# Low-half weight work split by pass between GpSimd and VectorE, with the MLP epilogue moved to ScalarE and the semaphores regrouped

A Trainium2 kernel in raw Bass, reviewed for correctness before it was run.

## The reference

~~~python
import numpy as np
import jax
import jax.numpy as jnp
def _softmax(x, axis=-1):
    return jax.nn.softmax(x, axis=axis)
def _gelu(x):
    return jax.nn.gelu(x, approximate=True)
def _silu(x):
    return jax.nn.silu(x)
def _sigmoid(x):
    return jax.nn.sigmoid(x)
def _layernorm(x, axis=-1, eps=1e-05):
    m = jnp.mean(x, axis=axis, keepdims=True)
    v = jnp.var(x, axis=axis, keepdims=True)
    return (x - m) / jnp.sqrt(v + eps)
def _scatter_add(tgt, idx, src, axis=0):
    return tgt.at[idx].add(src)
def _segment_sum(src, seg, n):
    return jax.ops.segment_sum(src, seg, n)
kernel_name = 'mk_dlrm_tower_d1_rec_r8_e760a1'
def setup_inputs(seed: int=0):
    np.random.seed(seed)
    _w = jnp.asarray
    def _rec_inputs():
        import jax
        import jax.numpy as jnp
        _tk = jax.random.key(seed)
        dense_ctx = jax.random.normal(jax.random.fold_in(_tk, 190), (1024, 16), jnp.float32)
        ids = jnp.stack([jax.random.randint(jax.random.fold_in(_tk, 200 + f), (1024,), 0, v, jnp.int32) for f, v in enumerate([1000, 1000, 1000, 12500, 125000, 1250, 1250, 1000, 1250, 1250, 1250, 12500, 1250, 125000, 12500, 12500, 12500, 1250, 1250, 1000, 1250, 12500, 1000, 1250, 1000, 1250, 12500, 125000, 1000, 1250, 1250, 1250])], axis=1)
        tbl_0 = 0.05 * jax.random.normal(jax.random.fold_in(_tk, 500 + 0), (1000, 64), jnp.float32)
        tbl_1 = 0.05 * jax.random.normal(jax.random.fold_in(_tk, 500 + 1), (1000, 64), jnp.float32)
        tbl_2 = 0.05 * jax.random.normal(jax.random.fold_in(_tk, 500 + 2), (1000, 64), jnp.float32)
        tbl_3 = 0.05 * jax.random.normal(jax.random.fold_in(_tk, 500 + 3), (12500, 64), jnp.float32)
        tbl_4 = 0.05 * jax.random.normal(jax.random.fold_in(_tk, 500 + 4), (125000, 64), jnp.float32)
        tbl_5 = 0.05 * jax.random.normal(jax.random.fold_in(_tk, 500 + 5), (1250, 64), jnp.float32)
        tbl_6 = 0.05 * jax.random.normal(jax.random.fold_in(_tk, 500 + 6), (1250, 64), jnp.float32)
        tbl_7 = 0.05 * jax.random.normal(jax.random.fold_in(_tk, 500 + 7), (1000, 64), jnp.float32)
        tbl_8 = 0.05 * jax.random.normal(jax.random.fold_in(_tk, 500 + 8), (1250, 64), jnp.float32)
        tbl_9 = 0.05 * jax.random.normal(jax.random.fold_in(_tk, 500 + 9), (1250, 64), jnp.float32)
        tbl_10 = 0.05 * jax.random.normal(jax.random.fold_in(_tk, 500 + 10), (1250, 64), jnp.float32)
        tbl_11 = 0.05 * jax.random.normal(jax.random.fold_in(_tk, 500 + 11), (12500, 64), jnp.float32)
        tbl_12 = 0.05 * jax.random.normal(jax.random.fold_in(_tk, 500 + 12), (1250, 64), jnp.float32)
        tbl_13 = 0.05 * jax.random.normal(jax.random.fold_in(_tk, 500 + 13), (125000, 64), jnp.float32)
        tbl_14 = 0.05 * jax.random.normal(jax.random.fold_in(_tk, 500 + 14), (12500, 64), jnp.float32)
        tbl_15 = 0.05 * jax.random.normal(jax.random.fold_in(_tk, 500 + 15), (12500, 64), jnp.float32)
        tbl_16 = 0.05 * jax.random.normal(jax.random.fold_in(_tk, 500 + 16), (12500, 64), jnp.float32)
        tbl_17 = 0.05 * jax.random.normal(jax.random.fold_in(_tk, 500 + 17), (1250, 64), jnp.float32)
        tbl_18 = 0.05 * jax.random.normal(jax.random.fold_in(_tk, 500 + 18), (1250, 64), jnp.float32)
        tbl_19 = 0.05 * jax.random.normal(jax.random.fold_in(_tk, 500 + 19), (1000, 64), jnp.float32)
        tbl_20 = 0.05 * jax.random.normal(jax.random.fold_in(_tk, 500 + 20), (1250, 64), jnp.float32)
        tbl_21 = 0.05 * jax.random.normal(jax.random.fold_in(_tk, 500 + 21), (12500, 64), jnp.float32)
        tbl_22 = 0.05 * jax.random.normal(jax.random.fold_in(_tk, 500 + 22), (1000, 64), jnp.float32)
        tbl_23 = 0.05 * jax.random.normal(jax.random.fold_in(_tk, 500 + 23), (1250, 64), jnp.float32)
        tbl_24 = 0.05 * jax.random.normal(jax.random.fold_in(_tk, 500 + 24), (1000, 64), jnp.float32)
        tbl_25 = 0.05 * jax.random.normal(jax.random.fold_in(_tk, 500 + 25), (1250, 64), jnp.float32)
        tbl_26 = 0.05 * jax.random.normal(jax.random.fold_in(_tk, 500 + 26), (12500, 64), jnp.float32)
        tbl_27 = 0.05 * jax.random.normal(jax.random.fold_in(_tk, 500 + 27), (125000, 64), jnp.float32)
        tbl_28 = 0.05 * jax.random.normal(jax.random.fold_in(_tk, 500 + 28), (1000, 64), jnp.float32)
        tbl_29 = 0.05 * jax.random.normal(jax.random.fold_in(_tk, 500 + 29), (1250, 64), jnp.float32)
        tbl_30 = 0.05 * jax.random.normal(jax.random.fold_in(_tk, 500 + 30), (1250, 64), jnp.float32)
        tbl_31 = 0.05 * jax.random.normal(jax.random.fold_in(_tk, 500 + 31), (1250, 64), jnp.float32)
        _rk = jax.random.fold_in(_tk, 7)
        W_top1 = 0.0441942 * jax.random.normal(jax.random.fold_in(_tk, 801), (512, 512), jnp.float32)
        W_top2 = 0.0441942 * jax.random.normal(jax.random.fold_in(_tk, 802), (512, 256), jnp.float32)
        W_top3 = 0.0625 * jax.random.normal(jax.random.fold_in(_tk, 803), (256, 1), jnp.float32)
        b_top1 = jnp.zeros((512,), jnp.float32)
        b_top2 = jnp.zeros((256,), jnp.float32)
        return (dense_ctx, ids, tbl_0, tbl_1, tbl_2, tbl_3, tbl_4, tbl_5, tbl_6, tbl_7, tbl_8, tbl_9, tbl_10, tbl_11, tbl_12, tbl_13, tbl_14, tbl_15, tbl_16, tbl_17, tbl_18, tbl_19, tbl_20, tbl_21, tbl_22, tbl_23, tbl_24, tbl_25, tbl_26, tbl_27, tbl_28, tbl_29, tbl_30, tbl_31, W_top1, b_top1, W_top2, b_top2, W_top3)
    dense_ctx, ids, tbl_0, tbl_1, tbl_2, tbl_3, tbl_4, tbl_5, tbl_6, tbl_7, tbl_8, tbl_9, tbl_10, tbl_11, tbl_12, tbl_13, tbl_14, tbl_15, tbl_16, tbl_17, tbl_18, tbl_19, tbl_20, tbl_21, tbl_22, tbl_23, tbl_24, tbl_25, tbl_26, tbl_27, tbl_28, tbl_29, tbl_30, tbl_31, W_top1, b_top1, W_top2, b_top2, W_top3 = _rec_inputs()
    def _L0_rec_setup():
        import jax, jax.numpy as jnp
        import numpy as np
        FIELDS = 32
        EMBED = 64
        BATCH = 1024
        PAIR = FIELDS * (FIELDS - 1) // 2
        def _pair_ids(fields):
            pairs = np.array([(i, j) for i in range(fields - 1) for j in range(i + 1, fields)], dtype=np.int32)
            return (jnp.asarray(pairs[:, 0]), jnp.asarray(pairs[:, 1]))
        key = jax.random.key(seed)
        k1, k2 = jax.random.split(key)
        inputs = jax.random.normal(k1, (BATCH, FIELDS, EMBED), dtype=jnp.float32)
        w = 0.05 * jax.random.normal(k2, (PAIR, EMBED, EMBED), dtype=jnp.float32)
        return {'inputs': inputs, 'w': w}
    _L0_rec_all = _L0_rec_setup()
    _L0_rec_in = {k: v for k, v in _L0_rec_all.items() if k in ('w',)}
    del _L0_rec_all
    return {'dense_ctx': dense_ctx, 'ids': ids, 'tbl_0': tbl_0, 'tbl_1': tbl_1, 'tbl_2': tbl_2, 'tbl_3': tbl_3, 'tbl_4': tbl_4, 'tbl_5': tbl_5, 'tbl_6': tbl_6, 'tbl_7': tbl_7, 'tbl_8': tbl_8, 'tbl_9': tbl_9, 'tbl_10': tbl_10, 'tbl_11': tbl_11, 'tbl_12': tbl_12, 'tbl_13': tbl_13, 'tbl_14': tbl_14, 'tbl_15': tbl_15, 'tbl_16': tbl_16, 'tbl_17': tbl_17, 'tbl_18': tbl_18, 'tbl_19': tbl_19, 'tbl_20': tbl_20, 'tbl_21': tbl_21, 'tbl_22': tbl_22, 'tbl_23': tbl_23, 'tbl_24': tbl_24, 'tbl_25': tbl_25, 'tbl_26': tbl_26, 'tbl_27': tbl_27, 'tbl_28': tbl_28, 'tbl_29': tbl_29, 'tbl_30': tbl_30, 'tbl_31': tbl_31, 'W_top1': W_top1, 'b_top1': b_top1, 'W_top2': W_top2, 'b_top2': b_top2, 'W_top3': W_top3, 'L0_rec_w': _L0_rec_in['w']}
def reference(dense_ctx, ids, tbl_0, tbl_1, tbl_2, tbl_3, tbl_4, tbl_5, tbl_6, tbl_7, tbl_8, tbl_9, tbl_10, tbl_11, tbl_12, tbl_13, tbl_14, tbl_15, tbl_16, tbl_17, tbl_18, tbl_19, tbl_20, tbl_21, tbl_22, tbl_23, tbl_24, tbl_25, tbl_26, tbl_27, tbl_28, tbl_29, tbl_30, tbl_31, W_top1, b_top1, W_top2, b_top2, W_top3, L0_rec_w):
    import jax
    import jax.numpy as jnp
    def _L0_rec_ref(inputs, w):
        import jax, jax.numpy as jnp
        import numpy as np
        FIELDS = 32
        EMBED = 64
        BATCH = 1024
        PAIR = FIELDS * (FIELDS - 1) // 2
        def _pair_ids(fields):
            pairs = np.array([(i, j) for i in range(fields - 1) for j in range(i + 1, fields)], dtype=np.int32)
            return (jnp.asarray(pairs[:, 0]), jnp.asarray(pairs[:, 1]))
        ids_x, ids_y = _pair_ids(FIELDS)
        p = inputs[:, ids_x, :]
        q = inputs[:, ids_y, :]
        pw = jnp.einsum('bpi,pij->bpj', p, w)
        out = jnp.einsum('bpj,bpj->bp', pw, q)
        return out
    e = jnp.stack([tbl_0[ids[:, 0]], tbl_1[ids[:, 1]], tbl_2[ids[:, 2]], tbl_3[ids[:, 3]], tbl_4[ids[:, 4]], tbl_5[ids[:, 5]], tbl_6[ids[:, 6]], tbl_7[ids[:, 7]], tbl_8[ids[:, 8]], tbl_9[ids[:, 9]], tbl_10[ids[:, 10]], tbl_11[ids[:, 11]], tbl_12[ids[:, 12]], tbl_13[ids[:, 13]], tbl_14[ids[:, 14]], tbl_15[ids[:, 15]], tbl_16[ids[:, 16]], tbl_17[ids[:, 17]], tbl_18[ids[:, 18]], tbl_19[ids[:, 19]], tbl_20[ids[:, 20]], tbl_21[ids[:, 21]], tbl_22[ids[:, 22]], tbl_23[ids[:, 23]], tbl_24[ids[:, 24]], tbl_25[ids[:, 25]], tbl_26[ids[:, 26]], tbl_27[ids[:, 27]], tbl_28[ids[:, 28]], tbl_29[ids[:, 29]], tbl_30[ids[:, 30]], tbl_31[ids[:, 31]]], axis=1)
    z = _L0_rec_ref(e, L0_rec_w)
    z = z.reshape(z.shape[0], -1)
    h = jnp.concatenate([z, dense_ctx], axis=1)
    h = jnp.maximum(h @ W_top1 + b_top1, 0.0)
    h = jnp.maximum(h @ W_top2 + b_top2, 0.0)
    y = h @ W_top3
    return y
_drawn_inputs = setup_inputs
def setup_inputs(seed=0):
    import zlib
    import numpy as np
    out = dict(_drawn_inputs(seed))
    spreads = {'b_top1': (0.0, 0.1), 'b_top2': (0.0, 0.1)}
    factors = {'tbl_0': 6.501,
     'tbl_1': 5.968,
     'tbl_2': 5.791,
     'tbl_3': 5.427,
     'tbl_4': 4.961,
     'tbl_5': 6.49,
     'tbl_6': 5.802,
     'tbl_7': 5.008,
     'tbl_8': 5.6,
     'tbl_9': 5.824,
     'tbl_10': 5.786,
     'tbl_11': 5.262,
     'tbl_12': 5.217,
     'tbl_13': 5.163,
     'tbl_14': 5.799,
     'tbl_15': 5.619,
     'tbl_16': 5.125,
     'tbl_17': 6.087,
     'tbl_18': 5.061,
     'tbl_19': 5.75,
     'tbl_20': 5.258,
     'tbl_21': 5.324,
     'tbl_22': 5.897,
     'tbl_23': 5.896,
     'tbl_24': 5.653,
     'tbl_25': 5.573,
     'tbl_26': 5.782,
     'tbl_27': 5.623,
     'tbl_28': 6.027,
     'tbl_29': 5.853,
     'tbl_30': 5.813,
     'tbl_31': 6.111}
    for name, (base, spread) in spreads.items():
        noise = np.random.default_rng([zlib.crc32(name.encode()), seed]).standard_normal(out[name].shape)
        drawn = base * np.exp(spread * noise) if base else spread * noise
        out[name] = jnp.asarray(drawn.astype(out[name].dtype))
    for name, factor in factors.items():
        out[name] = (out[name] * factor).astype(out[name].dtype)
    return out
~~~

## The kernel before

This version passed the check below.

~~~python
from contextlib import ExitStack
import concourse.bass as bass
from concourse import mybir
FIELDS, EMBED, BATCH, DENSE = 32, 64, 1024, 16
PAIRS = FIELDS * (FIELDS - 1) // 2
P = 128
COLS = 512
PASSES = BATCH // COLS
CHUNKS = COLS // P
COUPLES = FIELDS // 2
TILES = COUPLES * COUPLES
QUAD = 4
QUADS = TILES // QUAD
DUOS = TILES // 2
BLOCK = 16
BLOCKS = QUADS // BLOCK
H1, H2 = 512, 256
MLP_DUOS = 4
SLOTS = DUOS + MLP_DUOS
PS_BUFS = 3
W_RING = 4
S_RING = 4
Q_RING = 4
PROD_RING = 2
LOOKAHEAD = 2
AHEAD = 2
POOL_QUADS = [q for q in range(28, QUADS) if q % 2]
GATHERS_BETWEEN = 4
DVE_QUADS = QUADS - len(POOL_QUADS)
POOL_FROM = 0.8125
POOL_NEXT = 112
def tile_of(t):
    j = int(t ** 0.5 + 1e-9)
    return t - j * j, j
def first_duo(j):
    return j * j // 2
def couples_at(d):
    at = {j: max(0, first_duo(j) - LOOKAHEAD) for j in range(AHEAD, COUPLES)}
    for n in range(AHEAD):
        at[COUPLES + n] = DUOS - 4 * (AHEAD - n)
    return [j for j in at if at[j] == d]
def nth(h, n, per_pass):
    return h * per_pass + (per_pass + n)
def build(nc, out, ids, tables, wtiles, wtop1, btop1, wtop2, btop2, wtop3, dense_rows, eye, ones):
    f32, f32r, i32 = mybir.dt.float32, mybir.dt.float32r, mybir.dt.int32
    u32 = mybir.dt.uint32
    ALU = mybir.AluOpType
    ACT = mybir.ActivationFunctionType
    ctx = ExitStack()
    with ctx:
        def sb(name, shape, dt=f32):
            return ctx.enter_context(nc.sbuf_tensor(name, shape, dt))
        def ps(name, shape):
            return ctx.enter_context(nc.psum_tensor(name, shape, f32))
        def sem(name):
            return ctx.enter_context(nc.semaphore(name))
        rows = sb("rows", [P, COUPLES, CHUNKS, 2 * EMBED])
        xs = sb("xs", [P, FIELDS, COLS], f32r)
        qs = sb("qs", [P, Q_RING, COLS])
        wraw = sb("wraw", [P, W_RING, QUAD * P])
        whigh = sb("whigh", [P, S_RING, QUAD * P], f32r)
        wlow = sb("wlow", [P, S_RING, QUAD * P], f32r)
        prod = sb("prod", [P, PROD_RING * QUAD, COLS])
        zs = sb("zs", [P, BLOCKS, COLS])
        h1s = sb("h1s", [P, H1 // P, COLS])
        h2s = sb("h2s", [P, H2 // P, COLS])
        ys = sb("ys", [1, BATCH])
        wt1 = sb("wt1", [P, BLOCKS, H1])
        wt2 = sb("wt2", [P, H1 // P, H2])
        wt3 = sb("wt3", [P, H2 // P])
        b1 = sb("b1", [P, H1 // P])
        b2 = sb("b2", [P, H2 // P])
        idx = sb("idx", [P, PASSES * COUPLES * CHUNKS * 2], i32)
        ident = sb("ident", [P, P])
        window = sb("window", [P, 62])
        pbuf = ps("pbuf", [P, 2 * PS_BUFS, COLS])
        zacc = ps("zacc", [P, COLS])
        tps = ps("tps", [P, COLS])
        ids_loaded = sem("ids_loaded")
        consts_loaded = sem("consts_loaded")
        mlp_loaded = sem("mlp_loaded")
        gathered = [sem(f"gathered{j}") for j in range(COUPLES)]
        raw_loaded = [sem(f"raw_loaded{s}") for s in range(W_RING)]
        transposed = sem("transposed")
        x_high = sem("x_high")
        x_ready = sem("x_ready")
        w_high = sem("w_high")
        w_ready = sem("w_ready")
        w_ready_pool = sem("w_ready_pool")
        products = sem("products")
        drained = sem("drained")
        summed = sem("summed")
        z_ready = sem("z_ready")
        dense_loaded = sem("dense_loaded")
        y_stored = sem("y_stored")
        def wait_low(eng, h, q):
            past, of = divmod(q, QUADS)
            if of in POOL_QUADS:
                eng.wait_ge(w_ready_pool, nth(h, past * len(POOL_QUADS) + POOL_QUADS.index(of) + 1,
                                              len(POOL_QUADS)))
            else:
                n = sum(x not in POOL_QUADS for x in range(of + 1))
                eng.wait_ge(w_ready, nth(h, past * DVE_QUADS + n, DVE_QUADS))
        block = ctx.enter_context(nc.Block())
        @block.sync
        def _(sp):
            sp.dma_start(idx[:], ids).then_inc(ids_loaded, 16)
            def load_quad(q):
                for half in range(2):
                    sp.dma_start(wraw[EMBED * half:EMBED * (half + 1), q % W_RING, :],
                                 wtiles[q % QUADS]).then_inc(raw_loaded[q % W_RING], 16)
            for q in range(W_RING):
                load_quad(q)
            sp.dma_start(ident[:], eye).then_inc(consts_loaded, 16)
            sp.dma_start(window[:], ones).then_inc(consts_loaded, 16)
            with sp.Fori(0, PASSES) as h:
                for q in range(W_RING, QUADS + W_RING):
                    wait_low(sp, h, q - W_RING)
                    load_quad(q)
                    if q == 8:
                        sp.wait_ge(products, nth(h, DUOS + 2 - SLOTS, SLOTS))
                        sp.dma_start(zs[:], dense_rows[bass.ds(h, 1)].rearrange("o p b c -> (o p) b c")
                                     ).then_inc(dense_loaded, 16)
            sp.wait_ge(drained, SLOTS * (PASSES + 1))
            sp.dma_start(out, ys[:]).then_inc(y_stored, 16)
            sp.wait_ge(y_stored, 16)
        @block.gpsimd
        def _(pool):
            pool.sem_inc(w_ready_pool, len(POOL_QUADS))
            pool.wait_ge(ids_loaded, 16)
            def gather(h, j, c, f):
                if h and not c and not f:
                    pool.wait_ge(transposed, nth(h, j + 1 - COUPLES, COUPLES))
                n = ((h * COUPLES + j) * CHUNKS + c) * 2 + f
                pool.indirect_dma_start(
                    rows[:, j, c, f * EMBED:(f + 1) * EMBED], None, tables[2 * j + f],
                    bass.IndirectOffsetOnAxis(ap=idx[:, n:n + 1].bitcast(u32), axis=0),
                ).then_inc(gathered[j], 16)
            def low_halves_of_quad(h, q):
                pool.wait_ge(w_high, nth(h, q + 1, QUADS))
                nc.gpsimd.tensor_tensor(wlow[:, q % S_RING, :], wraw[:, q % W_RING, :],
                                        whigh[:, q % S_RING, :].bitcast(f32), ALU.subtract
                                        ).then_inc(w_ready_pool, 1)
            left = [(h, j, c, f) for h in range(PASSES) for j in range(COUPLES)
                    for c in range(CHUNKS) for f in range(2)]
            first = int(len(left) // PASSES * POOL_FROM)
            for g in left[:first]:
                gather(*g)
            left = left[first:]
            for h in range(PASSES):
                for q in POOL_QUADS:
                    low_halves_of_quad(h, q)
                    for g in left[:GATHERS_BETWEEN]:
                        gather(*g)
                    left = left[GATHERS_BETWEEN:]
                if h == 0:
                    n = max(0, int(POOL_NEXT) - (2 * COUPLES * CHUNKS * 2 - len(left) - COUPLES * CHUNKS * 2))
                    for g in left[:n]:
                        gather(*g)
                    left = left[n:]
            for g in left:
                gather(*g)
        @block.scalar
        def _(act):
            act.dma_start(wt1[:], wtop1).then_inc(mlp_loaded, 16)
            act.dma_start(wt2[:], wtop2).then_inc(mlp_loaded, 16)
            act.dma_start(wt3[:], wtop3).then_inc(mlp_loaded, 16)
            act.dma_start(b1[:], btop1).then_inc(mlp_loaded, 16)
            act.dma_start(b2[:], btop2).then_inc(mlp_loaded, 16)
            act.sem_inc(w_high, QUADS)
            act.sem_inc(x_high, COUPLES)
            def duos_before(n):
                return n if n > 0 else n - MLP_DUOS
            def high_halves_of_quad(h, q):
                slot = q % W_RING
                act.wait_ge(raw_loaded[slot], h * (32 * QUADS // W_RING) + 32 * (q // W_RING + 1))
                act.wait_ge(products, nth(h, duos_before(2 * (q - S_RING) + 2), SLOTS))
                nc.scalar.activation(whigh[:, q % S_RING, :], wraw[:, slot, :], ACT.Copy).then_inc(w_high, 1)
            def high_halves_of_couple(h, j):
                past, of = divmod(j, COUPLES)
                act.wait_ge(transposed, nth(h, j + 1, COUPLES))
                if j >= Q_RING:
                    act.wait_ge(drained, nth(h, first_duo(j - Q_RING + 1) + 1, SLOTS))
                else:
                    act.wait_ge(drained, nth(h, 0, SLOTS))
                nc.scalar.activation(qs[:, j % Q_RING, :], tps[:], ACT.Copy)
                last = ((COUPLES - 1) ** 2 + min(2 * of + 1, 2 * COUPLES - 2)) // 2 + 1
                act.wait_ge(products, nth(h, last + (past - 1) * SLOTS, SLOTS))
                for f in range(2):
                    a = EMBED * f
                    done = nc.scalar.activation(xs[a:a + EMBED, 2 * of + f, :], tps[a:a + EMBED, :], ACT.Copy)
                done.then_inc(x_high, 1)
            for q in range(S_RING - 1):
                high_halves_of_quad(0, q)
            for j in range(AHEAD):
                high_halves_of_couple(0, j)
            high_halves_of_quad(0, S_RING - 1)
            with act.Fori(0, PASSES) as h:
                for q in range(S_RING, QUADS + S_RING):
                    for d in (2 * (q - S_RING), 2 * (q - S_RING) + 1):
                        for j in couples_at(d):
                            high_halves_of_couple(h, j)
                    high_halves_of_quad(h, q)
        @block.vector
        def _(dve):
            dve.sem_inc(x_ready, COUPLES)
            dve.sem_inc(w_ready, DVE_QUADS)
            dve.sem_inc(drained, SLOTS)
            dve.sem_inc(z_ready, BLOCKS)
            def low_halves_of_quad(h, q):
                dve.wait_ge(w_high, nth(h, q + 1, QUADS))
                nc.vector.tensor_tensor(wlow[:, q % S_RING, :], wraw[:, q % W_RING, :],
                                        whigh[:, q % S_RING, :].bitcast(f32), ALU.subtract).then_inc(w_ready, 1)
            def low_halves_of_couple(h, j):
                dve.wait_ge(x_high, nth(h, j + 1, COUPLES))
                for f in range(2):
                    a, b = EMBED * f, EMBED * (1 - f)
                    i = (2 * j + f) % FIELDS
                    done = nc.vector.tensor_tensor(xs[b:b + EMBED, i, :], tps[a:a + EMBED, :],
                                                   xs[a:a + EMBED, i, :].bitcast(f32), ALU.subtract)
                done.then_inc(x_ready, 1)
            def multiply_duo(h, d):
                dve.wait_ge(products, nth(h, d + 1, SLOTS))
                dve.wait_ge(summed, nth(h, d // 2 + 1 - PROD_RING, QUADS))
                at, to = d % PS_BUFS * 2, d % (2 * PROD_RING) * 2
                ja, jb = tile_of(2 * d)[1] % Q_RING, tile_of(2 * d + 1)[1] % Q_RING
                if ja == jb:
                    q = qs[:, ja:ja + 1, :].to_broadcast([P, 2, COLS])
                    nc.vector.tensor_tensor(prod[:, to:to + 2, :], pbuf[:, at:at + 2, :], q,
                                            ALU.mult).then_inc(drained, 1)
                else:
                    nc.vector.tensor_tensor(prod[:, to, :], pbuf[:, at, :], qs[:, ja, :], ALU.mult)
                    nc.vector.tensor_tensor(prod[:, to + 1, :], pbuf[:, at + 1, :], qs[:, jb, :],
                                            ALU.mult).then_inc(drained, 1)
            def keep_block(h, b):
                dve.wait_ge(summed, nth(h, BLOCK * (b + 1), QUADS))
                if b == 0:
                    dve.wait_ge(dense_loaded, h * 16 + 16)
                nc.vector.tensor_tensor(zs[:, b, :], zacc[:], zs[:, b, :], ALU.add).then_inc(z_ready, 1)
            def relu_duo(h, n, to, bias):
                dve.wait_ge(products, nth(h, DUOS + n + 1, SLOTS))
                for m in range(2):
                    at = (DUOS + n) % PS_BUFS * 2 + m
                    done = nc.vector.tensor_scalar(to[:, m, :], pbuf[:, at, :], bias[:, m:m + 1], 0.0,
                                                   ALU.add, ALU.max)
                done.then_inc(drained, 1)
            low_halves_of_quad(0, 0)
            for j in range(AHEAD):
                low_halves_of_couple(0, j)
            for q in range(1, S_RING):
                low_halves_of_quad(0, q)
            with dve.Fori(0, PASSES) as h:
                for d in range(DUOS):
                    q = d // 2
                    for j in couples_at(d - 1) + (couples_at(0) if d == 0 else []) if d != 1 else []:
                        low_halves_of_couple(h, j)
                    multiply_duo(h, d)
                    if d % 2 == 0 and q > 0 and (q + S_RING - 1) % QUADS not in POOL_QUADS:
                        low_halves_of_quad(h, q + S_RING - 1)
                    if d % 2 and q and q % BLOCK == 0:
                        keep_block(h, q // BLOCK - 1)
                low_halves_of_quad(h, QUADS + S_RING - 1)
                dve.wait_ge(mlp_loaded, 5 * 16)
                keep_block(h, BLOCKS - 1)
                relu_duo(h, 0, h1s[:, 0:2, :], b1[:, 0:2])
                relu_duo(h, 1, h1s[:, 2:4, :], b1[:, 2:4])
                relu_duo(h, 2, h2s, b2)
                dve.wait_ge(products, nth(h, SLOTS, SLOTS))
                nc.vector.tensor_copy(ys[:, bass.ds(h * COLS, COLS)], pbuf[0:1, (SLOTS - 1) % PS_BUFS * 2, :]).then_inc(drained, 1)
        @block.tensor
        def _(pe):
            pe.sem_inc(transposed, COUPLES)
            pe.sem_inc(products, SLOTS)
            pe.sem_inc(summed, QUADS)
            pe.wait_ge(consts_loaded, 2 * 16)
            def transpose_couple(h, j):
                gathers = 16 * 2 * CHUNKS
                if j < COUPLES:
                    pe.wait_ge(gathered[j], (h + 1) * gathers)
                else:
                    assert PASSES == 2
                    pe.wait_ge(gathered[j % COUPLES], PASSES * gathers)
                pe.wait_ge(x_ready, nth(h, j, COUPLES))
                for c in range(CHUNKS):
                    done = nc.tensor.transpose(tps[:, c * P:(c + 1) * P], rows[:, j % COUPLES, c, :], ident[:])
                done.then_inc(transposed, 1)
            def products_of_duo(h, d):
                if d % 2 == 0:
                    wait_low(pe, h, d // 2)
                pe.wait_ge(drained, nth(h, d + 1 - PS_BUFS, SLOTS))
                for t in range(2 * d, 2 * d + 2):
                    i, j = tile_of(t)
                    if i == 2 * j:
                        pe.wait_ge(x_ready, nth(h, j + 1, COUPLES))
                    at = slice(t % QUAD * P, (t % QUAD + 1) * P)
                    to = pbuf[:, d % PS_BUFS * 2 + t % 2, :]
                    nc.tensor.matmul(to, whigh[:, t // QUAD % S_RING, at], xs[:, i, :], start=True, stop=False)
                    done = nc.tensor.matmul(to, wlow[:, t // QUAD % S_RING, at], xs[:, i, :],
                                            start=False, stop=True)
                done.then_inc(products, 1)
            def sum_quad(h, q):
                pe.wait_ge(drained, nth(h, 2 * q + 2, SLOTS))
                k = q % BLOCK
                if k == 0:
                    pe.wait_ge(z_ready, nth(h, q // BLOCK, BLOCKS))
                for g in range(QUAD):
                    done = nc.tensor.matmul(zacc[32 * g:32 * (g + 1), :], window[:, 30 - 2 * k:62 - 2 * k],
                                            prod[:, q % PROD_RING * QUAD + g, :],
                                            start=(k == 0), stop=(k == BLOCK - 1))
                done.then_inc(summed, 1)
            def layer(n, m, weights, inputs, kbs, first, last):
                for kb in kbs:
                    done = nc.tensor.matmul(pbuf[:, (DUOS + n) % PS_BUFS * 2 + m % 2, :],
                                            weights[:, kb, m * P:(m + 1) * P], inputs[:, kb, :],
                                            start=(kb == first), stop=(kb == last))
                return done
            for j in range(AHEAD):
                transpose_couple(0, j)
            with pe.Fori(0, PASSES) as h:
                for d in range(DUOS):
                    for j in couples_at(d):
                        transpose_couple(h, j)
                    products_of_duo(h, d)
                    if d % 2 and d > 1:
                        sum_quad(h, d // 2 - 1)
                last = BLOCKS - 1
                pe.wait_ge(drained, nth(h, DUOS + 1 - PS_BUFS, SLOTS))
                pe.wait_ge(z_ready, nth(h, last, BLOCKS))
                pe.wait_ge(mlp_loaded, 5 * 16)
                for m in range(2):
                    layer(0, m, wt1, zs, range(last), 0, last)
                sum_quad(h, QUADS - 1)
                pe.wait_ge(drained, nth(h, DUOS + 2 - PS_BUFS, SLOTS))
                for m in range(2, 4):
                    layer(1, m, wt1, zs, range(last), 0, last)
                pe.wait_ge(z_ready, nth(h, BLOCKS, BLOCKS))
                for n in range(2):
                    for m in range(2 * n, 2 * n + 2):
                        done = layer(n, m, wt1, zs, [last], 0, last)
                    done.then_inc(products, 1)
                pe.wait_ge(drained, nth(h, DUOS + 1, SLOTS))
                for m in range(2):
                    layer(2, m, wt2, h1s, [0, 1], 0, 3)
                pe.wait_ge(drained, nth(h, DUOS + 2, SLOTS))
                for m in range(2):
                    done = layer(2, m, wt2, h1s, [2, 3], 0, 3)
                done.then_inc(products, 1)
                pe.wait_ge(drained, nth(h, DUOS + 3, SLOTS))
                for kb in range(2):
                    done = nc.tensor.matmul(pbuf[0:1, (SLOTS - 1) % PS_BUFS * 2, :], wt3[:, kb:kb + 1],
                                            h2s[:, kb, :], start=(kb == 0), stop=(kb == 1))
                done.then_inc(products, 1)
def kernel(**inputs):
    import numpy as np
    import concourse.bacc as bacc
    from concourse import mybir as mb
    from concourse.bass_utils import run_bass_kernel_spmd
    w = np.asarray(inputs["L0_rec_w"])
    ids = np.asarray(inputs["ids"])
    dense = np.asarray(inputs["dense_ctx"])
    wtop1 = np.asarray(inputs["W_top1"])
    pair, n = {}, 0
    for i in range(FIELDS - 1):
        for j in range(i + 1, FIELDS):
            pair[i, j] = n
            n += 1
    wtiles = np.zeros((QUADS, EMBED, QUAD, 2, EMBED), np.float32)
    wt1 = np.zeros((P, BLOCKS, H1), np.float32)
    dense_rows = np.zeros((PASSES, P, BLOCKS, COLS), np.float32)
    for t in range(TILES):
        i, j = tile_of(t)
        q, g = t // QUAD, t % QUAD
        for s in range(2):
            row, b = 32 * g + 2 * (q % BLOCK) + s, q // BLOCK
            if 2 * j + s > i:
                wtiles[q, :, g, s] = w[pair[i, 2 * j + s]]
                wt1[row, b] = wtop1[pair[i, 2 * j + s]]
            else:
                wt1[row, b] = wtop1[PAIRS + j]
                for h in range(PASSES):
                    dense_rows[h, row, b] = dense[h * COLS:(h + 1) * COLS, j]
    window = np.zeros((P, 62), np.float32)
    window[:EMBED, 30] = 1
    window[EMBED:, 31] = 1
    arrays = {
        "ids_d": ids.reshape(PASSES, CHUNKS, P, COUPLES, 2).transpose(2, 0, 3, 1, 4).reshape(P, -1),
        "wtiles_d": wtiles.reshape(QUADS, EMBED, QUAD * P),
        "wtop1_d": wt1,
        "btop1_d": np.asarray(inputs["b_top1"]).reshape(H1 // P, P).T,
        "wtop2_d": np.asarray(inputs["W_top2"]).reshape(H1 // P, P, H2).transpose(1, 0, 2),
        "btop2_d": np.asarray(inputs["b_top2"]).reshape(H2 // P, P).T,
        "wtop3_d": np.asarray(inputs["W_top3"]).reshape(H2 // P, P).T,
        "dense_d": dense_rows,
        "eye_d": np.eye(P, dtype=np.float32),
        "window_d": window,
    }
    for f in range(FIELDS):
        arrays[f"tbl_{f}_d"] = np.asarray(inputs[f"tbl_{f}"])
    arrays = {k: np.ascontiguousarray(v) for k, v in arrays.items()}
    nc = bacc.Bacc("TRN2", target_bir_lowering=False, num_devices=1)
    ap = {k: nc.dram_tensor(k, v.shape, mb.dt.from_np(v.dtype), kind="ExternalInput").ap()
          for k, v in arrays.items()}
    out = nc.dram_tensor("y_d", (1, BATCH), mb.dt.float32, kind="ExternalOutput").ap()
    build(nc, out, ap["ids_d"], [ap[f"tbl_{f}_d"] for f in range(FIELDS)], ap["wtiles_d"], ap["wtop1_d"],
          ap["btop1_d"], ap["wtop2_d"], ap["btop2_d"], ap["wtop3_d"], ap["dense_d"], ap["eye_d"],
          ap["window_d"])
    r = run_bass_kernel_spmd(nc, [arrays], core_ids=[0])
    return r.results[0]["y_d"].reshape(BATCH, 1)
~~~

## The change

The change takes load off VectorE. In the second pass GpSimd computes every low half of the weights, and ScalarE takes over the bias, ReLU and output copy of the MLP. Because either engine may now finish a quad, readiness is counted per ring slot in `w_ready[s]`. The drain count is split into `drained` for pair products and `mlp_drained` for MLP buffers, and VectorE's pass loop is unrolled so that its share can differ per pass.

~~~diff
--- before.py
+++ after.py
@@ -23,13 +23,12 @@
 Q_RING = 4
 PROD_RING = 2
 LOOKAHEAD = 2
 AHEAD = 2
-POOL_QUADS = [q for q in range(28, QUADS) if q % 2]
-GATHERS_BETWEEN = 4
-DVE_QUADS = QUADS - len(POOL_QUADS)
-POOL_FROM = 0.8125
-POOL_NEXT = 112
+POOL_QUADS = [[q for q in range(29, QUADS) if q % 2], list(range(QUADS))]
+GATHERS_FIRST = 104
+GATHERS_BETWEEN = [4, 1]
+GATHERS_NEXT = 80
 def tile_of(t):
     j = int(t ** 0.5 + 1e-9)
     return t - j * j, j
 def first_duo(j):
@@ -84,24 +83,18 @@
         transposed = sem("transposed")
         x_high = sem("x_high")
         x_ready = sem("x_ready")
         w_high = sem("w_high")
-        w_ready = sem("w_ready")
-        w_ready_pool = sem("w_ready_pool")
+        w_ready = [sem(f"w_ready{s}") for s in range(S_RING)]
         products = sem("products")
         drained = sem("drained")
+        mlp_drained = sem("mlp_drained")
         summed = sem("summed")
         z_ready = sem("z_ready")
         dense_loaded = sem("dense_loaded")
         y_stored = sem("y_stored")
         def wait_low(eng, h, q):
-            past, of = divmod(q, QUADS)
-            if of in POOL_QUADS:
-                eng.wait_ge(w_ready_pool, nth(h, past * len(POOL_QUADS) + POOL_QUADS.index(of) + 1,
-                                              len(POOL_QUADS)))
-            else:
-                n = sum(x not in POOL_QUADS for x in range(of + 1))
-                eng.wait_ge(w_ready, nth(h, past * DVE_QUADS + n, DVE_QUADS))
+            eng.wait_ge(w_ready[q % S_RING], nth(h, q // S_RING + 1, QUADS // S_RING))
         block = ctx.enter_context(nc.Block())
         @block.sync
         def _(sp):
             sp.dma_start(idx[:], ids).then_inc(ids_loaded, 16)
@@ -120,14 +113,13 @@
                     if q == 8:
                         sp.wait_ge(products, nth(h, DUOS + 2 - SLOTS, SLOTS))
                         sp.dma_start(zs[:], dense_rows[bass.ds(h, 1)].rearrange("o p b c -> (o p) b c")
                                      ).then_inc(dense_loaded, 16)
-            sp.wait_ge(drained, SLOTS * (PASSES + 1))
+            sp.wait_ge(mlp_drained, MLP_DUOS * (PASSES + 1))
             sp.dma_start(out, ys[:]).then_inc(y_stored, 16)
             sp.wait_ge(y_stored, 16)
         @block.gpsimd
         def _(pool):
-            pool.sem_inc(w_ready_pool, len(POOL_QUADS))
             pool.wait_ge(ids_loaded, 16)
             def gather(h, j, c, f):
                 if h and not c and not f:
                     pool.wait_ge(transposed, nth(h, j + 1 - COUPLES, COUPLES))
@@ -139,28 +131,22 @@
             def low_halves_of_quad(h, q):
                 pool.wait_ge(w_high, nth(h, q + 1, QUADS))
                 nc.gpsimd.tensor_tensor(wlow[:, q % S_RING, :], wraw[:, q % W_RING, :],
                                         whigh[:, q % S_RING, :].bitcast(f32), ALU.subtract
-                                        ).then_inc(w_ready_pool, 1)
+                                        ).then_inc(w_ready[q % S_RING], 1)
             left = [(h, j, c, f) for h in range(PASSES) for j in range(COUPLES)
                     for c in range(CHUNKS) for f in range(2)]
-            first = int(len(left) // PASSES * POOL_FROM)
-            for g in left[:first]:
-                gather(*g)
-            left = left[first:]
+            total = len(left)
+            def gather_up_to(n):
+                while left and total - len(left) < n:
+                    gather(*left.pop(0))
+            gather_up_to(GATHERS_FIRST)
             for h in range(PASSES):
-                for q in POOL_QUADS:
+                if h:
+                    gather_up_to(total // PASSES + GATHERS_NEXT)
+                for q in POOL_QUADS[h]:
                     low_halves_of_quad(h, q)
-                    for g in left[:GATHERS_BETWEEN]:
-                        gather(*g)
-                    left = left[GATHERS_BETWEEN:]
-                if h == 0:
-                    n = max(0, int(POOL_NEXT) - (2 * COUPLES * CHUNKS * 2 - len(left) - COUPLES * CHUNKS * 2))
-                    for g in left[:n]:
-                        gather(*g)
-                    left = left[n:]
-            for g in left:
-                gather(*g)
+                    gather_up_to(total - len(left) + GATHERS_BETWEEN[h])
         @block.scalar
         def _(act):
             act.dma_start(wt1[:], wtop1).then_inc(mlp_loaded, 16)
             act.dma_start(wt2[:], wtop2).then_inc(mlp_loaded, 16)
@@ -168,8 +154,9 @@
             act.dma_start(b1[:], btop1).then_inc(mlp_loaded, 16)
             act.dma_start(b2[:], btop2).then_inc(mlp_loaded, 16)
             act.sem_inc(w_high, QUADS)
             act.sem_inc(x_high, COUPLES)
+            act.sem_inc(mlp_drained, MLP_DUOS)
             def duos_before(n):
                 return n if n > 0 else n - MLP_DUOS
             def high_halves_of_quad(h, q):
                 slot = q % W_RING
@@ -179,47 +166,64 @@
             def high_halves_of_couple(h, j):
                 past, of = divmod(j, COUPLES)
                 act.wait_ge(transposed, nth(h, j + 1, COUPLES))
                 if j >= Q_RING:
-                    act.wait_ge(drained, nth(h, first_duo(j - Q_RING + 1) + 1, SLOTS))
+                    act.wait_ge(drained, nth(h, first_duo(j - Q_RING + 1) + 1, DUOS))
                 else:
-                    act.wait_ge(drained, nth(h, 0, SLOTS))
+                    act.wait_ge(drained, nth(h, 0, DUOS))
                 nc.scalar.activation(qs[:, j % Q_RING, :], tps[:], ACT.Copy)
                 last = ((COUPLES - 1) ** 2 + min(2 * of + 1, 2 * COUPLES - 2)) // 2 + 1
                 act.wait_ge(products, nth(h, last + (past - 1) * SLOTS, SLOTS))
                 for f in range(2):
                     a = EMBED * f
                     done = nc.scalar.activation(xs[a:a + EMBED, 2 * of + f, :], tps[a:a + EMBED, :], ACT.Copy)
                 done.then_inc(x_high, 1)
+            def relu_duo(h, n, to, bias):
+                act.wait_ge(products, nth(h, DUOS + n + 1, SLOTS))
+                for m in range(2):
+                    at = (DUOS + n) % PS_BUFS * 2 + m
+                    done = nc.scalar.activation(to[:, m, :], pbuf[:, at, :], ACT.Relu, bias=bias[:, m:m + 1])
+                done.then_inc(mlp_drained, 1)
             for q in range(S_RING - 1):
                 high_halves_of_quad(0, q)
             for j in range(AHEAD):
                 high_halves_of_couple(0, j)
             high_halves_of_quad(0, S_RING - 1)
+            act.wait_ge(mlp_loaded, 5 * 16)
             with act.Fori(0, PASSES) as h:
                 for q in range(S_RING, QUADS + S_RING):
                     for d in (2 * (q - S_RING), 2 * (q - S_RING) + 1):
                         for j in couples_at(d):
                             high_halves_of_couple(h, j)
                     high_halves_of_quad(h, q)
+                relu_duo(h, 0, h1s[:, 0:2, :], b1[:, 0:2])
+                relu_duo(h, 1, h1s[:, 2:4, :], b1[:, 2:4])
+                relu_duo(h, 2, h2s, b2)
+                act.wait_ge(products, nth(h, SLOTS, SLOTS))
+                nc.scalar.activation(ys[:, bass.ds(h * COLS, COLS)], pbuf[0:1, (SLOTS - 1) % PS_BUFS * 2, :],
+                                     ACT.Copy).then_inc(mlp_drained, 1)
         @block.vector
         def _(dve):
             dve.sem_inc(x_ready, COUPLES)
-            dve.sem_inc(w_ready, DVE_QUADS)
-            dve.sem_inc(drained, SLOTS)
+            for slot in range(S_RING):
+                dve.sem_inc(w_ready[slot], QUADS // S_RING)
+            dve.sem_inc(drained, DUOS)
             dve.sem_inc(z_ready, BLOCKS)
             def low_halves_of_quad(h, q):
                 dve.wait_ge(w_high, nth(h, q + 1, QUADS))
                 nc.vector.tensor_tensor(wlow[:, q % S_RING, :], wraw[:, q % W_RING, :],
-                                        whigh[:, q % S_RING, :].bitcast(f32), ALU.subtract).then_inc(w_ready, 1)
+                                        whigh[:, q % S_RING, :].bitcast(f32), ALU.subtract).then_inc(w_ready[q % S_RING], 1)
             def low_halves_of_couple(h, j):
                 dve.wait_ge(x_high, nth(h, j + 1, COUPLES))
                 for f in range(2):
                     a, b = EMBED * f, EMBED * (1 - f)
                     i = (2 * j + f) % FIELDS
                     done = nc.vector.tensor_tensor(xs[b:b + EMBED, i, :], tps[a:a + EMBED, :],
                                                    xs[a:a + EMBED, i, :].bitcast(f32), ALU.subtract)
                 done.then_inc(x_ready, 1)
+            def on_pool(h, q):
+                h, q = h + q // QUADS, q % QUADS
+                return h < PASSES and q in POOL_QUADS[h]
             def multiply_duo(h, d):
                 dve.wait_ge(products, nth(h, d + 1, SLOTS))
                 dve.wait_ge(summed, nth(h, d // 2 + 1 - PROD_RING, QUADS))
                 at, to = d % PS_BUFS * 2, d % (2 * PROD_RING) * 2
@@ -236,38 +240,24 @@
                 dve.wait_ge(summed, nth(h, BLOCK * (b + 1), QUADS))
                 if b == 0:
                     dve.wait_ge(dense_loaded, h * 16 + 16)
                 nc.vector.tensor_tensor(zs[:, b, :], zacc[:], zs[:, b, :], ALU.add).then_inc(z_ready, 1)
-            def relu_duo(h, n, to, bias):
-                dve.wait_ge(products, nth(h, DUOS + n + 1, SLOTS))
-                for m in range(2):
-                    at = (DUOS + n) % PS_BUFS * 2 + m
-                    done = nc.vector.tensor_scalar(to[:, m, :], pbuf[:, at, :], bias[:, m:m + 1], 0.0,
-                                                   ALU.add, ALU.max)
-                done.then_inc(drained, 1)
             low_halves_of_quad(0, 0)
             for j in range(AHEAD):
                 low_halves_of_couple(0, j)
             for q in range(1, S_RING):
                 low_halves_of_quad(0, q)
-            with dve.Fori(0, PASSES) as h:
+            for h in range(PASSES):
                 for d in range(DUOS):
-                    q = d // 2
-                    for j in couples_at(d - 1) + (couples_at(0) if d == 0 else []) if d != 1 else []:
+                    for j in {0: couples_at(0), 1: []}.get(d, couples_at(d - 1)):
                         low_halves_of_couple(h, j)
                     multiply_duo(h, d)
-                    if d % 2 == 0 and q > 0 and (q + S_RING - 1) % QUADS not in POOL_QUADS:
-                        low_halves_of_quad(h, q + S_RING - 1)
-                    if d % 2 and q and q % BLOCK == 0:
-                        keep_block(h, q // BLOCK - 1)
-                low_halves_of_quad(h, QUADS + S_RING - 1)
-                dve.wait_ge(mlp_loaded, 5 * 16)
+                    q = d // 2 + S_RING
+                    if d % 2 and not on_pool(h, q):
+                        low_halves_of_quad(h, q)
+                    if d % 2 and d // 2 and d // 2 % BLOCK == 0:
+                        keep_block(h, d // 2 // BLOCK - 1)
                 keep_block(h, BLOCKS - 1)
-                relu_duo(h, 0, h1s[:, 0:2, :], b1[:, 0:2])
-                relu_duo(h, 1, h1s[:, 2:4, :], b1[:, 2:4])
-                relu_duo(h, 2, h2s, b2)
-                dve.wait_ge(products, nth(h, SLOTS, SLOTS))
-                nc.vector.tensor_copy(ys[:, bass.ds(h * COLS, COLS)], pbuf[0:1, (SLOTS - 1) % PS_BUFS * 2, :]).then_inc(drained, 1)
         @block.tensor
         def _(pe):
             pe.sem_inc(transposed, COUPLES)
             pe.sem_inc(products, SLOTS)
@@ -283,12 +273,20 @@
                 pe.wait_ge(x_ready, nth(h, j, COUPLES))
                 for c in range(CHUNKS):
                     done = nc.tensor.transpose(tps[:, c * P:(c + 1) * P], rows[:, j % COUPLES, c, :], ident[:])
                 done.then_inc(transposed, 1)
+            def buffer_is_free(h, slot):
+                last = slot - PS_BUFS
+                if 0 <= last < DUOS:
+                    pe.wait_ge(drained, nth(h, last + 1, DUOS))
+                elif last < 0:
+                    pe.wait_ge(mlp_drained, nth(h, last + 1, MLP_DUOS))
+                else:
+                    pe.wait_ge(mlp_drained, nth(h, last + 1 - DUOS, MLP_DUOS))
             def products_of_duo(h, d):
                 if d % 2 == 0:
                     wait_low(pe, h, d // 2)
-                pe.wait_ge(drained, nth(h, d + 1 - PS_BUFS, SLOTS))
+                buffer_is_free(h, d)
                 for t in range(2 * d, 2 * d + 2):
                     i, j = tile_of(t)
                     if i == 2 * j:
                         pe.wait_ge(x_ready, nth(h, j + 1, COUPLES))
@@ -298,9 +296,9 @@
                     done = nc.tensor.matmul(to, wlow[:, t // QUAD % S_RING, at], xs[:, i, :],
                                             start=False, stop=True)
                 done.then_inc(products, 1)
             def sum_quad(h, q):
-                pe.wait_ge(drained, nth(h, 2 * q + 2, SLOTS))
+                pe.wait_ge(drained, nth(h, 2 * q + 2, DUOS))
                 k = q % BLOCK
                 if k == 0:
                     pe.wait_ge(z_ready, nth(h, q // BLOCK, BLOCKS))
                 for g in range(QUAD):
@@ -323,30 +321,31 @@
                     products_of_duo(h, d)
                     if d % 2 and d > 1:
                         sum_quad(h, d // 2 - 1)
                 last = BLOCKS - 1
-                pe.wait_ge(drained, nth(h, DUOS + 1 - PS_BUFS, SLOTS))
+                buffer_is_free(h, DUOS)
                 pe.wait_ge(z_ready, nth(h, last, BLOCKS))
                 pe.wait_ge(mlp_loaded, 5 * 16)
                 for m in range(2):
                     layer(0, m, wt1, zs, range(last), 0, last)
                 sum_quad(h, QUADS - 1)
-                pe.wait_ge(drained, nth(h, DUOS + 2 - PS_BUFS, SLOTS))
+                buffer_is_free(h, DUOS + 1)
                 for m in range(2, 4):
                     layer(1, m, wt1, zs, range(last), 0, last)
                 pe.wait_ge(z_ready, nth(h, BLOCKS, BLOCKS))
                 for n in range(2):
                     for m in range(2 * n, 2 * n + 2):
                         done = layer(n, m, wt1, zs, [last], 0, last)
                     done.then_inc(products, 1)
-                pe.wait_ge(drained, nth(h, DUOS + 1, SLOTS))
+                buffer_is_free(h, DUOS + 2)
+                pe.wait_ge(mlp_drained, nth(h, 1, MLP_DUOS))
                 for m in range(2):
                     layer(2, m, wt2, h1s, [0, 1], 0, 3)
-                pe.wait_ge(drained, nth(h, DUOS + 2, SLOTS))
+                pe.wait_ge(mlp_drained, nth(h, 2, MLP_DUOS))
                 for m in range(2):
                     done = layer(2, m, wt2, h1s, [2, 3], 0, 3)
                 done.then_inc(products, 1)
-                pe.wait_ge(drained, nth(h, DUOS + 3, SLOTS))
+                pe.wait_ge(mlp_drained, nth(h, 3, MLP_DUOS))
                 for kb in range(2):
                     done = nc.tensor.matmul(pbuf[0:1, (SLOTS - 1) % PS_BUFS * 2, :], wt3[:, kb:kb + 1],
                                             h2s[:, kb, :], start=(kb == 0), stop=(kb == 1))
                 done.then_inc(products, 1)
~~~

## The check

The check is the build for the chip, then a run in the instruction-level simulator with its race detector on. The run must end, and the outputs must be finite and agree with the reference within bounds. The ways it can end:

A. it passes
B. a data race: two accesses to the same memory (SBUF, PSUM or DRAM) that nothing orders, a PSUM bank conflict among them
C. a semaphore race: a wait that different increments can meet, or an increment or clear that is not ordered with a wait and can change what the wait sees
D. deadlock or hang: instructions wait on each other for ever, whether the build finds the cycle, the simulator stops, or the run times out
E. NaN or inf turns up in an output or on the way
F. wrong values: finite, but they differ from the reference by more than the check allows
G. a read of memory that was never written or still holds another tile's data, or an access out of bounds
H. the build refuses the kernel: no space, an operand or instruction that the hardware rules do not allow, or a check of the builder such as low-precision accumulation
I. the chip stops the program with an error

## The review, before the run

**`w_ready[slot]`, two incrementers.** This is the place that deserves the least trust.
- The base is 16 and each pass adds 16 per slot. `nth(h, q // S_RING + 1, QUADS // S_RING)` for pass 1, quad 0 asks for 33, which is 16+16+1.
- Coverage in pass 0: VectorE does 0–3 in the preamble, then 4–28 and even 30–62. Pool does odd 29–63.
- `on_pool(0, 64..67)` maps to pass 1 quads 0–3, so VectorE skips them and Pool does them. `on_pool(1, 64..67)` is false, so VectorE does the four surplus quads, and ACT and SP still feed those.
- Each quad is therefore done exactly once.
- The increment for q+4 needs `w_high`. ACT raises that only after `products` covers quad q, and PE had waited for q's increment before those matmuls.
- SP also waits on quad q before it loads q+4, and that load gates ACT through `raw_loaded`. Both waiters thus precede the next increment, and the VectorE-to-Pool handovers (25→29, 27→31, 60→64, 62→66) are ordered.

**`wlow`, `whigh`, `wraw`.** The same chain orders reuse: products of q-4, then the high half, then the low half. SP overwrites `wraw` only after `wait_low` of q-4.

**`drained` and `mlp_drained`.**
- `drained` has base 128 and 128 increments per pass, VectorE only. All its remaining waits now use `DUOS`.
- `mlp_drained` has base 4 and 4 increments per pass, ACT only. SP's final wait is 4·3 = 12, which is 4+8.

**PSUM `pbuf`.** A pass has 132 slots, a multiple of 3.
- In pass 1, slots 0, 1, 2 follow MLP slots 129, 130, 131. `nth(h, last + 1, MLP_DUOS)` gives 6, 7, 8, which are ReLU 1, ReLU 2 and the output copy.
- Slots 128, 129, 130 wait for 126, 127, 128 drained duos.
- Slot 131 reuses slot 128's buffer after `mlp_drained` 3, which is past ReLU 0.
- ACT reads only after the matching `products` count, so no bank is shared between engines at once.

**`h1s`, `h2s`, `ys`, `zs`.**
- Layer 2 waits for `mlp_drained` 1 and 2, and layer 3 waits for 3.
- Rewriting `h1s` in pass 1 follows `products` that PE raises after its pass 0 reads.
- The dense reload of `zs` still waits for 130 products of the previous pass.
- `keep_block` waits on `dense_loaded` 16, then 32.

**`qs`, `tps`, `xs`.**
- Couple 16 needs `drained` 85, since couple 12 ends in duo 84. Couples 2 and 3 of pass 1 need all 128 duos of pass 0.
- The `tps` handshake and the `xs` products waits are unchanged.

**Gathers.**
- 104 come first, then 18·4 reach 176, then up to 208, then one per quad finishes 256 after pass 1 quad 47.
- In pass 0, couples 13, 14, 15 are issued after Pool quads 31, 35, 39. PE needs them at duos 82, 96, 110.
- Next-pass couples 0 and 1 come after quads 43 and 47, and are needed at duos 120 and 124.
- In pass 1, couple 10 comes after quad 7 (needed at duo 48) and couple 15 after quad 47 (needed at duo 110).
- Every `transposed` wait refers to a pass 0 transpose already reachable.

**Deadlock.**
- VectorE's low half of quad q moved to duo 2(q-4)+1. ACT's high half needs exactly that many products plus one, which VectorE has already waited for.
- All `couples_at` values are even duos, so ACT reaches the high half without needing later VectorE work.
- ACT raises `w_high` through quad 67 before its ReLUs, so Pool can start pass 1. PE's MLP needs nothing from ACT beyond those ReLUs.
- `mlp_loaded` needs five DMAs, 80, all issued earlier by ACT.

**Operands and numerics.** `ACT.Relu` with a `[P,1]` fp32 bias from PSUM to fp32 SBUF is legal and equals add-then-max. The ScalarE page of the Trainium skill lists relu and copy as filler in every table set. The dynamic `ys` slice only moves from one engine's loop to another's.

Chances: A 91%, B 2%, C 3%, D 2%, E 0.3%, F 0.5%, G 0.3%, H 0.7%, I 0.2%.

Forecast: A

## The result

The version passed the check.

## Which parts matter

Each of these was run through the same check:

- the change without its part at lines 183 to 204 (from `act.wait_ge(drained, nth(h, first_duo(j - Q_RING + 1) + 1, SLOTS))`) of the kernel before: deadlocked ("DeadlockException: Deadlock detected! / simulate(): machine quiescent with 26 timeline(s) still parked — deadlock: /   core 0 I-1281: parked on SemWait { wait: SyncWait { sync_type: semaphore, id: 132, ant_name: Some("drained"), wait_mode: sem_ge_imm, wait_value: Some(132), wait_reg: None }, receive_overhead_ns: 8 }")
- the change without its part at lines 327 to 348 (from `pe.wait_ge(drained, nth(h, DUOS + 1 - PS_BUFS, SLOTS))`) of the kernel before: deadlocked ("DeadlockException: Deadlock detected! / simulate(): machine quiescent with 11 timeline(s) still parked — deadlock: /   core 0 I-1004: parked on SemWait { wait: SyncWait { sync_type: semaphore, id: 126, ant_name: Some("w_high"), wait_mode: sem_ge_imm, wait_value: Some(133), wait_reg: None }, receive_overhead_ns: 35 }")

## Why

The change splits one count into two, so every wait has to follow its new base. `dve.sem_inc(drained, DUOS)` starts `drained` at 128 and VectorE adds 128 per pass. `act.sem_inc(mlp_drained, MLP_DUOS)` starts `mlp_drained` at 4 and ScalarE adds 4 per pass. Two runs with a part left out test this bookkeeping.

**ScalarE part left out.** In the preamble, `high_halves_of_couple(0, 0)` waits on `transposed` and then on `drained`, and only later does `done.then_inc(x_high, 1)`. With the old per-pass number the wait asks for 132, the value in the message, while `drained` stands at 128. VectorE's order is `low_halves_of_couple(0, 0)`, which needs `x_high` 17, and only then its first `multiply_duo`. ScalarE therefore waits for VectorE's products, and VectorE waits for ScalarE's increment behind that wait. With `nth(h, 0, DUOS)` the wait asks for 128 and passes at once. This part also carries the ReLUs, and the run does not test them separately.

**TensorE epilogue waits left out.** TensorE's order is the 128 duos, then the `drained` wait, then `sum_quad(h, QUADS - 1)`. The old wait asks for 132 + 126 = 258. VectorE's order in pass 0 is 128 multiplications, then `keep_block(h, BLOCKS - 1)`, which needs `summed` 128. It stops there with `drained` at 256, because the last quad's sum stands behind TensorE's wait.

The printed waiter is further down the chain. `w_high` 133 is 64 + 64 + 5, GpSimd's wait for pass 1, quad 4. ScalarE raised `w_high` to 132 for quads 0 to 67 of pass 0. It then waits in `relu_duo` for `products` 261, which TensorE never reaches. In the full change, `buffer_is_free(h, DUOS)` asks for 128 + 126 = 254.

**`pbuf` across the pass boundary.** 132 slots is a multiple of 3, so slots 0, 1, 2 of pass 1 reuse the buffers of slots 129, 130, 131. `nth(h, last + 1, MLP_DUOS)` asks for 6, 7 and 8, the second ReLU, the third ReLU and the output copy. Testing `drained` there instead would not by itself order TensorE's write after ScalarE's read (not run).

**`w_ready[s]` with two incrementers.**
- Each quad is done once. `on_pool` maps quads 64 to 67 of pass 0 to GpSimd's quads 0 to 3 of pass 1. At the end of pass 1 it returns false, and VectorE does the four surplus quads.
- Increments on one slot are ordered. The low half of q+4 needs `w_high`, which ScalarE raises after the products of q, and TensorE passed `wait_low` for q before those.
- SP passes `wait_low` for q before it loads q+4, so its wait also comes before the next increment.
- A single shared count would let GpSimd's and VectorE's increments for neighbouring quads stand in for each other (not run).

**MLP on ScalarE.** `act.wait_ge(mlp_loaded, 5 * 16)` comes before the biases are read. TensorE waits for `mlp_drained` 1, 2 and 3 of the pass before reading `h1s` and `h2s`. SP's final wait is 4·3 = 12, which equals 4 + 8.

The full version passed, so its values, its ordering under the race detector and its termination held in that run. The runs do not isolate `on_pool`, the gather schedule, the per-slot counts or the `mlp_loaded` wait. Those rest on the code and on the one full pass. Whether the change is faster is not shown.

## On a chip

`relu_duo` attaches its increment only to the second of two activations, so TensorE's read of the first half relies on ScalarE's writes landing in order. The Trainium skill's PSUM page calls that queue strict FIFO and says engine-attached updates fire on instruction completion. It does not state the landing order of two instructions' writes, and no chip run is shown.

## The review in hindsight

The forecast of A was right. The deciding step was counting the split semaphores: "`drained` has base 128 and 128 increments per pass, VectorE only. All its remaining waits now use `DUOS`." Both runs with a part left out hang on exactly this: a wait sized by `SLOTS` against a count that starts at `DUOS` and grows by `DUOS` per pass.

The slot-to-buffer arithmetic, with `mlp_drained` 6, 7, 8 at the start of pass 1, and the final 4·3 = 12 also agree with the code.

One gap is real though harmless. The review worked out the `drained` waits for couples 2, 3 and 16, but not the preamble waits of couples 0 and 1. There the base alone decides whether the kernel starts, 128 against 132, and that is where the first partial version hung.

It named `w_ready[slot]` as the place deserving least trust. Its ordering argument follows from the code, but neither partial run isolates that place.

## What to carry to other kernels

When a semaphore is split or its per-pass total changes, recompute every wait on it with the new base, starting with the preamble waits that the base alone must satisfy. Both partial versions here hung because waits still used the old total. In a deadlock report, the printed waiter may stand far from the cause: GpSimd's wait on `w_high` 133 came from a `drained` wait on TensorE that asked for 258 of at most 256.
